# A change to a kernel

A Trainium2 kernel in raw Bass. Each change is traced through the code before it is run; then its result is given, and at the end why.

## The inputs

The reference program's inputs, by name, type and shape:

~~~text
L0_attn_x: float32 [4, 1024, 128]
L0_attn_ln1_g: float32 [128]
L0_attn_ln1_b: float32 [128]
L0_attn_Wq: float32 [128, 1024]
L0_attn_Wk: float32 [128, 1024]
L0_attn_Wv: float32 [128, 1024]
L0_attn_Wo: float32 [1024, 128]
L0_attn_ln2_g: float32 [128]
L0_attn_ln2_b: float32 [128]
L0_attn_Wf1: float32 [128, 512]
L0_attn_Wf2: float32 [512, 128]
L0_ffn_w1_w: float32 [512, 128]
L0_ffn_w1_s: float32 [512]
L0_ffn_w2_w: float32 [512, 128]
L0_ffn_w2_s: float32 [512]
L0_ffn_h1_w: float32 [512, 512]
L0_ffn_h1_s: float32 [512]
L0_ffn_h2_w: float32 [512, 512]
L0_ffn_h2_s: float32 [512]
L0_ffn_w3_w: float32 [128, 512]
L0_ffn_w3_s: float32 [128]
~~~

## The kernel

This version passes the check below. Parts that the changes do not touch are left out, as marked.

~~~python
from contextlib import ExitStack
import concourse.bass as bass
from concourse import mybir
P = 128
ALU = mybir.AluOpType
ACT = mybir.ActivationFunctionType
F32 = mybir.dt.float32
F32R = mybir.dt.float32r
EPS_LN = 1e-5
EPS_DEN = 1e-6
TILE = 512
Q = TILE // P
PAIR = ("A", "B")
class Steps:
    def __init__(self, sem, base, names):
        assert len(set(names)) == len(names)
        self.sem, self.base, self.names = sem, base, names
        self.at = {name: n + 1 for n, name in enumerate(names)}
        self.next = 0
    def step(self, name):
        assert self.names[self.next % len(self.names)] == name, (name, self.names[self.next % len(self.names)])
        self.next += 1
        return self.sem, 1
    def done(self, name, i, back=0):
        return self.sem, i * len(self.names) + (self.base + self.at[name] - back * len(self.names))
    def end(self, iterations):
        return self.base + iterations * len(self.names)
class Ring:
    def __init__(self, jobs, size, loop=True):
        self.place, self.before = {}, {}
        for n, job in enumerate(jobs):
# ... lines 32 to 40 left out
class Banks:
    def __init__(self, jobs, loop=True):
        self.bank = {job: bank for job, bank, _, _ in jobs}
        self.prior = {}
        for n, (job, bank, _, _) in enumerate(jobs):
            same = [k for k, j in enumerate(jobs) if j[1] == bank]
# ... lines 47 to 51 left out
        if job in self.prior:
            steps, name, back = self.prior[job]
            eng.wait_ge(*steps.done(name, i, back))
# ... lines 55 to 63 stand in the diff
    NB = t["L0_attn_x"].shape[0]
    NT = NTOK // TILE
    NI = NT // 2
    SUP = NT // NB
# ... lines 68 to 76 stand in the diff
    def sb(stack, name, shape, dt=F32):
        return stack.enter_context(nc.sbuf_tensor(name, shape, dt))
    def view(dram):
        return dram.rearrange("(n q p) d -> n p q d", q=Q, p=P)
    with ctx:
        ident = sb(ctx, "ident", [P, P])
        mask = sb(ctx, "mask", [P, 4, P])
        wh = sb(ctx, "wh", [P, WCOLS], F32R)
        wl = sb(ctx, "wl", [P, WCOLS], F32R)
        fh = sb(ctx, "fh", [P, 2 * DH_], F32R)
        fl = sb(ctx, "fl", [P, 2 * DH_], F32R)
        wah = sb(ctx, "wah", [P, 4 * DA], F32R)
        wal = sb(ctx, "wal", [P, 4 * DA], F32R)
        NV = 4 * KT + 5
        sc = sb(ctx, "sc", [P, NV])
        s3 = sb(ctx, "s3", [P, 1])
        affine = sc[:, NV - 4:NV]
        spare = sb(ctx, "spare", [P, 5])
        power = sb(ctx, "power", [P, Q])
        x1_d = nc.dram_tensor("x1_scratch", (NTOK, D), F32).ap()
        y_d = nc.dram_tensor("y_scratch", (NTOK, D), F32).ap()
# ... lines 98 to 120 stand in the diff
            gate = [sb(s, f"gate{k}", [P, TILE]) for k in range(NS)]
            yf = [sb(s, f"yf{u}", [P, TILE]) for u in PAIR]
            xo = [sb(s, f"xo{u}", [P, Q, D]) for u in PAIR]
            bst = [sb(s, f"bst{u}", [P, Q, 6]) for u in PAIR]
# ... lines 125 to 130 stand in the diff
            axp = sb(s, "axp", [P, Q, D])
            axc = sb(s, "axc", [P, Q, D])
            axn = sb(s, "axn", [P, Q, D])
            ahh = [sb(s, f"ahh{h}", [P, TILE // 2], F32R) for h in range(2)]
            ahl = [sb(s, f"ahl{h}", [P, TILE // 2], F32R) for h in range(2)]
            ahf = sb(s, "ahf", [P, TILE // 2])
            qf = [sb(s, f"qf{h}", [P, PR, TILE // 2]) for h in range(2)]
            kt_ = [sb(s, f"kt{k}", [P, DA]) for k in range(2)]
            vt = [sb(s, f"vt{k}", [P, H, HW]) for k in range(2)]
            kf = sb(s, "kf", [P, PR, P])
            am = sb(s, "am", [P, 4, 4, P])
            state = sb(s, "state", [P, PR, PW])
            ot = sb(s, "ot", [P, H, DH])
            oh = sb(s, "oh", [P, PR, TILE // 2], F32R)
            ol = sb(s, "ol", [P, PR, TILE // 2], F32R)
            NE = 2
            ee = [sb(s, f"ee{k}", [P, TILE]) for k in range(NE)]
            rr = [sb(s, f"rr{k}", [P, TILE]) for k in range(NE)]
            den = sb(s, "den", [P, 3, 6])
            rden = sb(s, "rden", [P, 3, 6])
            ayf = sb(s, "ayf", [P, TILE])
            ay = sb(s, "ay", [P, Q, D])
            axs = sb(s, "axs", [P, Q, D])
            abst = sb(s, "abst", [P, Q, 6])
# ... lines 155 to 167 stand in the diff
        plan = []
        def phase(iterations, **names):
            steps = {e: Steps(sems[e], base[e], names.get(e, [])) for e in ENG}
            for e in ENG:
                base[e] = steps[e].end(iterations)
            plan.append(steps)
            return steps
# ... lines 175 to 193 stand in the diff
                pool.append(f"lo_{name}")
            def layer(name, u):
                for m in range(KT):
                    if name == "L1" and tern:
                        pe.extend([f"g{u}{m}", f"v{u}{m}"])
# ... lines 199 to 205 left out
            def stats(u):
                dve.extend([f"st{u}", f"ag{u}", f"ve{u}", f"xn{u}"])
# ... lines 208 to 212 left out
            seq = LAYERS[kind]
# ... lines 214 to 218 left out
            for k, name in enumerate(seq[1:-1]):
# ... lines 220 to 227 left out
            pe.extend(["W3B", "yTA", "yTB"])
            act.append("yB")
            dve.extend(["resA", "resB"])
            pro_dve = [f"{n}{u}" for u in PAIR for n in ("st", "ag", "ve", "xn")] + [f"hi_n{u}" for u in PAIR]
            pro_pool = [f"rs{u}" for u in PAIR] + [f"lo_n{u}" for u in PAIR]
            pro = phase(1, pe=["nTA", "nTB"], act=["hfA", "hfB"], dve=pro_dve, pool=pro_pool)
            loop = phase(NI, pe=pe, act=act, dve=dve, pool=pool)
            A, V = loop["act"], loop["dve"]
            jobs, n = [], 0
            for name in pe:
                if name[:2] == "nT":
                    jobs.append((name, 6, A, "hf" + name[2]))
                elif name[:2] == "yT":
                    jobs.append((name, 7, V, "res" + name[2]))
                else:
                    if name[:2] == "W3":
# ... lines 244 to 246 left out
                    elif name[0] == "v":
                        by = (V, "mul" + name[1:])
                    else:
                        by = (A, "gelu_" + name)
# ... lines 251 to 257 stand in the diff
            lists = {}
            for part in ("pro", "loop"):
                pe, act, dve, pool, phis, jobs, count = [], [], [], [], [], [], {"P": 0, "O": 0}
# ... lines 261 to 264 left out
                def phi(name):
                    phis.append(name)
                    job("P", name, "act", f"r_{name}")
                    act.extend([f"e_{name}", f"r_{name}"])
                    dve.append(f"phi_{name}")
                def kv(c):
                    for h in range(2):
                        phi(f"K{c}{h}")
                    for h in range(2):
                        job("P", f"V{c}{h}", "act", f"v{c}{h}")
                        act.append(f"v{c}{h}")
                def norm(h):
                    job("P", f"nT{h}", "act", f"hf{h}")
                    act.append(f"hf{h}")
                    dve.extend([f"hh{h}", f"hl{h}"])
# ... lines 280 to 342 left out
            for part, its in (("pro", 1), ("loop", NT)):
                pe, act, dve, pool, phis, jobs = lists[part]
                X = phase(its, pe=pe, act=act, dve=dve, pool=pool)
# ... lines 346 to 351 left out
        attn = attention_plan()
        ffn2 = ffn_plan("plain")
        ffn3 = ffn_plan("ternary")
        ffn1.update(n=0, ln=x_in, res=x_in, dst=x1_d, hi=wh, lo=wl, gain=None)
        ffn2.update(n=1, ln=y_d, res=xs_d, dst=x2_d, hi=fh, lo=fl, gain=(affine[:, 2:3], affine[:, 3:4]))
        ffn3.update(n=2, ln=x2_d, res=x2_d, dst=out, hi=wh, lo=wl, gain=None)
# ... lines 358 to 387 stand in the diff
                        sp.wait_ge(*V.done(f"res{U}", i, 1))
                        sp.dma_start(xres[u][:, :, :], res[i * 2 + u]).then_inc(in_res[u], 16)
                    for u, U in enumerate(PAIR):
                        sp.wait_ge(*V.done(f"res{U}", i))
                        sp.dma_start(dst[i * 2 + u], xo[u][:, :, :]).then_inc(out_x[u], 16)
                for u in range(2):
                    sp.wait_ge(out_x[u], 16 * NI * (n + 1) + 16)
            ffn_dma(ffn1)
            all_before(sp, attn["pro"])
            sp.dma_start(ax[:, :, :], view(x1_d)[0]).then_inc(in_ax, 16)
            L = attn["loop"]
            all_before(sp, L)
            with sp.Fori(0, NT) as i:
                sp.wait_ge(*L["dve"].done("xp", i, 1))
                sp.dma_start(ax[:, :, :], view(x1_d)[(i + 1) % NT]).then_inc(in_ax, 16)
                sp.wait_ge(*L["pool"].done("ys", i, 1))
                sp.dma_start(axr[:, :, :], view(x1_d)[i]).then_inc(in_ar, 16)
                sp.wait_ge(*L["dve"].done("y", i))
                sp.dma_start(view(y_d)[i], ay[:, :, :]).then_inc(out_y, 16)
                sp.wait_ge(*L["pool"].done("ys", i))
                sp.dma_start(view(xs_d)[i], axs[:, :, :]).then_inc(out_xs, 16)
            sp.wait_ge(out_y, 16 * NT + 16)
            sp.wait_ge(out_xs, 16 * NT + 16)
# ... lines 411 to 413 left out
        def _(pe):
            def transposes(dst, sources, steps, name):
                for k, src in enumerate(sources):
# ... lines 417 to 436 stand in the diff
                all_before(pe, L)
# ... lines 438 to 444 stand in the diff
                    ins.then_inc(*L["pe"].step(name))
                def norm(u, U, i):
                    pe.wait_ge(*L["dve"].done(f"xn{U}", i))
                    banks.wait_empty(pe, f"nT{U}", i)
                    transposes(ps[banks.bank[f"nT{U}"]], [xn[u][:, q, :] for q in range(Q)], L["pe"], f"nT{U}")
                def first(u, U, i):
                    hi_in, lo_in = (a[u][:, :].rearrange("p (k n) -> p k n", k=1) for a in (nh, nl))
                    pe.wait_ge(*L["pool"].done(f"lo_n{U}", i, 1))
                    for m in range(KT):
                        if kind == "ternary":
                            product(f"g{U}{m}", i, lambda k: W1 + m * P, hi_in, lo_in, [0])
                            product(f"v{U}{m}", i, lambda k: W2 + m * P, hi_in, lo_in, [0])
                        else:
                            product(f"L1{U}{m}", i, lambda k: m * P, hi_in, lo_in, [0])
                def hidden(name, before, off, src, u, U, i):
                    pe.wait_ge(*L["pool"].done(f"lo_{before}{U}{KT - 1}", i))
                    for m in range(KT):
                        product(f"{name}{U}{m}", i, lambda k: off + k * DH_ + m * P, ah[u][src], al[u][src], range(KT))
# ... lines 463 to 469 stand in the diff
                    if kind == "ternary":
                        hidden("H1", "L1", H1, 0, 0, "A", i)
                        norm(1, "B", i)
                        hidden("H1", "L1", H1, 0, 1, "B", i)
                        hidden("H2", "H1", H2, 1, 0, "A", i)
                        hidden("H2", "H1", H2, 1, 1, "B", i)
                        last("H2", W3, 0, 0, "A", i)
                        last("H2", W3, 0, 1, "B", i)
                    else:
                        last("L1", DH_, 0, 0, "A", i)
                        norm(1, "B", i)
                        last("L1", DH_, 0, 1, "B", i)
                    for u, U in enumerate(PAIR):
                        pe.wait_ge(*L["act"].done(f"y{U}", i))
# ... lines 484 to 489 stand in the diff
                X["banks"].wait_empty(pe, name, i)
                return ps[X["banks"].bank[name]]
            def three(b, pairs, name, X):
                parts = [p_ for wh_, wl_, mh, ml in pairs for p_ in ((wh_, mh), (wl_, mh), (wh_, ml))]
                for n, (w, m) in enumerate(parts):
                    ins = nc.tensor.matmul(b, w, m, start=(n == 0), stop=(n == len(parts) - 1))
# ... lines 496 to 500 left out
            def keys_values(X, c, i):
                own = slice((c % 2) * P, (c % 2 + 1) * P)
                lh, ll = ahh[c // 2][:, own], ahl[c // 2][:, own]
                for w, kind in ((1, "K"), (2, "V")):
                    for h in range(2):
                        cols = slice(w * DA + h * TILE, w * DA + (h + 1) * TILE)
                        three(bank(X, f"{kind}{c}{h}", i)[:, :], [(lh, ll, wah[:, cols], wal[:, cols])], f"{kind}{c}{h}", X)
            def queries(X, name, i):
                h, j = int(name[0]), int(name[1])
                b = bank(X, f"Q{name}", i)
                for n in range(2):
                    cols = slice((2 * j + n) * P, (2 * j + n + 1) * P)
                    three(b[:, n * 2 * P:(n + 1) * 2 * P], [(wah[:, cols], wal[:, cols], ahh[h][:, :], ahl[h][:, :])],
# ... lines 514 to 519 left out
            def scores(X, c, j, i):
# ... lines 521 to 525 left out
                for n in range(4):
                    p, cols = 4 * j + n, slice(n * P, (n + 1) * P)
                    ia = nc.tensor.matmul(ba[:, cols], kf[0:DH, p, :], qf[c // 2][0:DH, p, own], start=True, stop=True)
                    ib = nc.tensor.matmul(bb[:, cols], kf[DH:P, p, :], qf[c // 2][DH:P, p, own], start=True, stop=True)
                ia.then_inc(*X["pe"].step(f"S{c}a{j}"))
                ib.then_inc(*X["pe"].step(f"S{c}b{j}"))
# ... lines 532 to 542 left out
            with pe.Fori(0, NT) as i:
                for c in C:
# ... lines 545 to 568 left out
                    for g, (p0, p1) in enumerate(OG):
# ... lines 570 to 574 left out
                        ins.then_inc(*L["pe"].step(f"D{c}{g}"))
# ... lines 576 to 580 left out
                    if c % 2:
                        pe.wait_ge(*L["dve"].done(f"ol{c}1", i))
                        three(bank(L, f"WO{c // 2}", i)[:, 0:2 * P],
                              [(wah[:, 3 * DA + p * P:3 * DA + (p + 1) * P], wal[:, 3 * DA + p * P:3 * DA + (p + 1) * P],
                                oh[:, p, :], ol[:, p, :]) for p in range(PR)], f"WO{c // 2}", L)
# ... lines 586 to 591 left out
        def _(act):
            def ffn_act(f):
                G, L = f["pro"], f["loop"]
                tern = f["kind"] == "ternary"
# ... lines 596 to 602 left out
                        last = max(j for j in range(len(f["splits"])) if j % NF == k)
                        act.wait_ge(*L["pool"].done("lo_" + f["splits"][last], i, 1))
                def normalised(dst, src):
# ... lines 606 to 612 stand in the diff
                all_before(act, L)
                def norm(u, U, i):
                    act.wait_ge(*L["pe"].done(f"nT{U}", i))
                    slot_free(f"n{U}", i)
                    normalised(slot(f"n{U}")[:, :], ps[f["banks"].bank[f"nT{U}"]][:, :]).then_inc(*L["act"].step(f"hf{U}"))
                def silu(U, i):
                    for m in range(KT):
# ... lines 620 to 626 left out
                        nc.scalar.activation(gate[k % NS][:, :], ps[f["banks"].bank[f"g{U}{m}"]][:, :], ACT.Silu,
                                             scale=sc[:, m:m + 1]).then_inc(*L["act"].step(f"silu{U}{m}"))
                def gelu(name, scale, U, i):
                    for m in range(KT):
                        act.wait_ge(*L["pe"].done(f"{name}{U}{m}", i))
                        slot_free(f"{name}{U}{m}", i)
                        s_ = sc[:, scale + m:scale + m + 1] if scale is not None else 1.0
                        nc.scalar.activation(slot(f"{name}{U}{m}")[:, :], ps[f["banks"].bank[f"{name}{U}{m}"]][:, :],
                                             ACT.Gelu, scale=s_).then_inc(*L["act"].step(f"gelu_{name}{U}{m}"))
                def evacuate(u, U, i):
                    act.wait_ge(*L["pe"].done(f"W3{U}", i))
                    act.wait_ge(*L["pe"].done(f"yT{U}", i, 1))
                    nc.scalar.activation(yf[u][:, :], ps[f["banks"].bank[f"W3{U}"]][:, :], ACT.Identity,
                                         scale=s3[:, 0:1] if tern else 1.0).then_inc(*L["act"].step(f"y{U}"))
                with act.Fori(0, NI) as i:
                    if tern:
# ... lines 643 to 645 left out
                        gelu("H1", 2 * KT, "A", i)
                        norm(1, "B", i)
                        gelu("H1", 2 * KT, "B", i)
                        gelu("H2", 3 * KT, "A", i)
                        gelu("H2", 3 * KT, "B", i)
                        evacuate(0, "A", i)
                    else:
                        gelu("L1", None, "A", i)
                        gelu("L1", None, "B", i)
                        norm(0, "A", i)
# ... lines 656 to 661 stand in the diff
                k, src = X["phis"].place[name], ps[X["banks"].bank[name]]
                if X["phis"].prior(name):
                    last, back = X["phis"].prior(name)
                    act.wait_ge(*X["dve"].done(f"phi_{last}", i, back))
                act.wait_ge(*X["pe"].done(name, i))
                nc.scalar.activation(ee[k][:, :], src[:, :], ACT.Exp).then_inc(*X["act"].step(f"e_{name}"))
                nc.scalar.activation(rr[k][:, :], src[:, :], ACT.Relu).then_inc(*X["act"].step(f"r_{name}"))
            def norm(X, h, i):
# ... lines 670 to 672 left out
                nc.scalar.activation(ahf[:, :], ps[X["banks"].bank[f"nT{h}"]][:, 0:2 * P], ACT.Identity,
                                     scale=affine[:, 0:1], bias=affine[:, 1:2]).then_inc(*X["act"].step(f"hf{h}"))
            def keys_values(X, c, i):
                for h in range(2):
                    exp_relu(X, f"K{c}{h}", i)
                if X["loop"]:
                    act.wait_ge(*X["pe"].done(f"D{(c - 2) % Q}2", i, 1 if c in (1,) else 0))
                for h in range(2):
                    act.wait_ge(*X["pe"].done(f"V{c}{h}", i))
                    nc.scalar.copy(vt[c % 2][:, h * H // 2:(h + 1) * H // 2, 0:DH],
                                   ps[X["banks"].bank[f"V{c}{h}"]][:, :].rearrange("p (h d) -> p h d", d=DH))\
                        .then_inc(*X["act"].step(f"v{c}{h}"))
            def transposed_keys(X, c, i):
                for j in range(2):
                    act.wait_ge(*X["pe"].done(f"KT{c}{j}", i))
                    nc.scalar.copy(kf[:, 4 * j:4 * j + 4, :],
                                   ps[X["banks"].bank[f"KT{c}{j}"]][:, :].rearrange("p (k n) -> p k n", n=P))\
# ... lines 690 to 698 left out
            with act.Fori(0, NT) as i:
                for c in C:
# ... lines 701 to 710 left out
                    for j in range(2):
# ... lines 712 to 714 left out
                        nc.scalar.copy(oh[:, 4 * j:4 * j + 4, (c % 2) * P:(c % 2 + 1) * P],
                                       ps[L["banks"].bank[f"OT{c}{j}"]][:, :].rearrange("p (k n) -> p k n", n=P))\
                            .then_inc(*L["act"].step(f"oh{c}{j}"))
                    if c % 2:
# ... lines 719 to 722 left out
                        nc.scalar.copy(ayf[:, h * 2 * P:(h + 1) * 2 * P], ps[L["banks"].bank[f"WO{h}"]][:, 0:2 * P])\
# ... lines 724 to 727 left out
        def _(dve):
            S = setup["dve"]
            nc.vector.memset(power[:, 0:1], -0.5).then_inc(pe_did, PRIME)
            nc.vector.memset(power[:, 1:2], -0.5).then_inc(act_did, PRIME)
            nc.vector.memset(power[:, 2:3], -0.5).then_inc(pool_did, PRIME)
            nc.vector.memset(power[:, 3:4], -0.5).then_inc(dve_did, PRIME)
            for k, s_ in enumerate((*out_x, out_y, out_xs)):
# ... lines 735 to 758 stand in the diff
                loads = n * (NI + 1)
                def stats(u, U, X, i, arrived):
                    dve.wait_ge(in_ln[u], arrived)
                    for q in range(Q):
                        ins = nc.vector.bn_stats(bst[u][:, q, :], xln[u][:, q, :])
# ... lines 764 to 775 left out
                    for q in range(Q):
                        ins = nc.vector.tensor_scalar(xn[u][:, q, :], xln[u][:, q, :], bag[u][:, q, 0:1],
                                                      rs[u][:, q:q + 1], ALU.subtract, ALU.mult)
# ... lines 779 to 785 stand in the diff
                    dve.wait_ge(*G["act"].done(f"hf{U}", 0))
                    leading(G, f"n{U}", full[u], nh[u][:, :], 0)
                all_before(dve, L)
# ... lines 789 to 801 left out
                def gated(u, U, i):
                    dve.wait_ge(*L["pe"].done(f"W3{U}", i, 1))
                    for m in range(KT):
# ... lines 805 to 809 left out
                        nc.vector.scalar_tensor_tensor(slot(f"L1{name}")[:, :], ps[f["banks"].bank[f"v{name}"]][:, :],
                                                       sc[:, KT + m:KT + m + 1], gate[k % NS][:, :], ALU.mult, ALU.mult)\
                            .then_inc(*L["dve"].step(f"mul{name}"))
                        dve.wait_ge(*L["dve"].done(f"mul{name}", i))
                        leading(L, f"L1{name}", slot(f"L1{name}"), ah[u][0][:, m, :], i)
                def activated(name, dst, reader, back, u, U, i):
                    dve.wait_ge(*L["pe"].done(reader, i, back))
                    for m in range(KT):
# ... lines 818 to 823 stand in the diff
                        else:
                            activated("L1", 0, f"W3{U}", 1, u, U, i)
                        stats(u, U, L, i, i * 16 + 16 * (loads + 2))
                    norm(0, "A", i)
                    if tern:
                        activated("H1", 1, f"H2A{KT - 1}", 1, 0, "A", i)
                        norm(1, "B", i)
                        activated("H1", 1, f"H2B{KT - 1}", 1, 1, "B", i)
                        activated("H2", 0, f"H1A{KT - 1}", 0, 0, "A", i)
                        activated("H2", 0, f"H1B{KT - 1}", 0, 1, "B", i)
                    else:
                        norm(1, "B", i)
                    for u, U in enumerate(PAIR):
                        dve.wait_ge(*L["pe"].done(f"yT{U}", i))
                        dve.wait_ge(in_res[u], i * 16 + 16 * (n * NI + 1))
                        dve.wait_ge(out_x[u], i * 16 + 16 * (n * NI + 1))
                        nc.vector.tensor_tensor(xo[u][:, :, :], ps[f["banks"].bank[f"yT{U}"]][:, :].rearrange("p (q d) -> p q d", d=D),
                                                xres[u][:, :, :], ALU.add).then_inc(*L["dve"].step(f"res{U}"))
            ffn_dve(ffn1)
            G, L = attn["pro"], attn["loop"]
# ... lines 844 to 846 left out
            def phi(X, name, i):
                if name[0] == "Q":
                    h, j = int(name[1]), int(name[2])
                    dst = qf[h][:, 2 * j:2 * j + 2, :]
                    if X["loop"] and j == 0:
                        dve.wait_ge(*X["pe"].done(f"O{2 * h + 1}2", i, h))
                else:
                    c, h = int(name[1]), int(name[2])
                    dst = kt_[c % 2][:, h * TILE:(h + 1) * TILE]
                    if X["loop"] and h == 0:
                        dve.wait_ge(*X["pe"].done(f"D{(c - 2) % Q}2", i, 1 if c == 1 else 0))
# ... lines 858 to 871 left out
            def once(X, i):
# ... lines 873 to 878 left out
                for q in range(Q):
                    ins = nc.vector.tensor_scalar(axp[:, q, :], ax[:, q, :], abag[:, q, 0:1], ar1[:, q:q + 1],
                                                  ALU.subtract, ALU.mult)
                ins.then_inc(*X["dve"].step("xp"))
            def twice(X, i):
# ... lines 884 to 887 left out
                for q in range(Q):
                    ins = nc.vector.tensor_scalar(axn[:, q, :], axp[:, q, :], ar2[:, q:q + 1], None, ALU.mult)
                ins.then_inc(*X["dve"].step("xn"))
            def norm(X, h, i):
# ... lines 892 to 896 left out
                nc.vector.tensor_tensor(ahl[h][:, :], ahf[:, :], ahh[h][:, :].bitcast(F32), ALU.subtract)\
                    .then_inc(*X["dve"].step(f"hl{h}"))
            def masked(X, c, j, i):
                for g in ("a", "b"):
                    dve.wait_ge(*X["pe"].done(f"S{c}{g}{j}", i))
                    nc.vector.tensor_tensor(am[:, 2 * j + (g == "b"), :, :],
                                            ps[X["banks"].bank[f"S{c}{g}{j}"]][:, :].rearrange("p (h n) -> p h n", n=P),
                                            mask[:, :, :], ALU.mult).then_inc(*X["dve"].step(f"am{c}{g}{j}"))
            all_before(dve, G)
            for k in range(2):
                nc.vector.memset(vt[k][:, :, DH:DH + 1], 1.0)
                nc.vector.memset(vt[k][:, :, DH + 1:DH + 2], 0.0)
            stats(G, 0)
            once(G, 0)
            twice(G, 0)
# ... lines 912 to 919 left out
            all_before(dve, L)
            with dve.Fori(0, NB) as b_:
                nc.vector.memset(state[:, :, :], 0.0)
                with dve.Fori(0, SUP) as s_:
                    i = b_ * SUP + s_
                    for c in C:
# ... lines 926 to 929 left out
                        for g, (p0, p1) in enumerate(OG):
                            nh_ = 2 * (p1 - p0)
                            src = ps[L["banks"].bank[f"O{c}{g}"]][:, 0:nh_ * HW].rearrange("p (h w) -> p h w", w=HW)
                            dve.wait_ge(*L["pe"].done(f"O{c}{g}", i))
                            small(L, f"dm{c}{g}", i, nc.vector.tensor_scalar(den[:, g, 0:nh_], src[:, :, DH], EPS_DEN, None, ALU.max))
# ... lines 935 to 944 left out
                        for g, (p0, p1) in enumerate(OG):
                            src = ps[L["banks"].bank[f"D{c}{g}"]][:, 0:(p1 - p0) * PW].rearrange("p (k w) -> p k w", w=PW)
                            dve.wait_ge(*L["pe"].done(f"D{c}{g}", i))
                            for name, rows, cols in (("sa", slice(0, DH), slice(0, HW)), ("sb", slice(DH, P), slice(HW, PW))):
                                nc.vector.tensor_tensor(state[rows, p0:p1, cols], src[rows, :, cols], state[rows, p0:p1, cols],
# ... lines 950 to 952 left out
                        for j in range(2):
                            dve.wait_ge(*L["act"].done(f"oh{c}{j}", i))
                            own = slice((c % 2) * P, (c % 2 + 1) * P)
                            nc.vector.tensor_tensor(ol[:, 4 * j:4 * j + 4, own],
                                                    ps[L["banks"].bank[f"OT{c}{j}"]][:, :].rearrange("p (k n) -> p k n", n=P),
                                                    oh[:, 4 * j:4 * j + 4, own].bitcast(F32), ALU.subtract)\
# ... lines 959 to 966 left out
                    nc.vector.tensor_tensor(ay[:, :, :], ps[L["banks"].bank["yT"]][:, :].rearrange("p (q d) -> p q d", d=D),
                                            axc[:, :, :], ALU.add).then_inc(*L["dve"].step("y"))
            ffn_dve(ffn2)
            ffn_dve(ffn3)
        @block.gpsimd
# ... lines 972 to 981 stand in the diff
                                    pattern=[[0, 4], [1, P]], channel_multiplier=-1).then_inc(*S.step("mask"))
            def ffn_pool(f):
                G, L = f["pro"], f["loop"]
                tern = f["kind"] == "ternary"
                def rest(X, name, src, hi, dst, i):
                    pool.wait_ge(*X["dve"].done(f"hi_{name}", i))
                    nc.gpsimd.tensor_tensor(dst, src[:, :], hi.bitcast(F32), ALU.subtract)\
                        .then_inc(*X["pool"].step(f"lo_{name}"))
# ... lines 990 to 996 stand in the diff
                    rest(G, f"n{U}", full[u], nh[u][:, :], nl[u][:, :], 0)
                all_before(pool, L)
                def slot(name):
                    return full[f["splits"].index(name) % NF]
                def layer(name, dst, u, U, i):
                    for m in range(KT):
                        rest(L, f"{name}{U}{m}", slot(f"{name}{U}{m}"), ah[u][dst][:, m, :], al[u][dst][:, m, :], i)
                def norm(u, U, i):
                    rest(L, f"n{U}", slot(f"n{U}"), nh[u][:, :], nl[u][:, :], i)
                with pool.Fori(0, NI) as i:
                    for u, U in enumerate(PAIR):
# ... lines 1008 to 1010 left out
                    if tern:
                        layer("H1", 1, 0, "A", i)
                        norm(1, "B", i)
                        layer("H1", 1, 1, "B", i)
                        layer("H2", 0, 0, "A", i)
                        layer("H2", 0, 1, "B", i)
                    else:
                        norm(1, "B", i)
            ffn_pool(ffn1)
            G, L = attn["pro"], attn["loop"]
            def root(X, name, after, dst, src, i):
                pool.wait_ge(*X["dve"].done(after, i))
                nc.gpsimd.tensor_tensor(dst[:, :], src[:, :], power[:, :], ALU.pow).then_inc(*X["pool"].step(name))
            all_before(pool, G)
            root(G, "r1", "ve", ar1, av, 0)
            root(G, "r2", "v3", ar2, av3, 0)
            all_before(pool, L)
            with pool.Fori(0, NT) as i:
                root(L, "r1", "ve", ar1, av, i)
                root(L, "r2", "v3", ar2, av3, i)
                pool.wait_ge(*L["dve"].done("y", i))
                pool.wait_ge(in_ar, i * 16 + 16)
                pool.wait_ge(out_xs, i * 16 + 16)
# ... lines 1034 to 1053 stand in the diff
    return got.results[0]["out_0"]
~~~

## The check

Each version is built for the chip and then run in the instruction-level simulator with its race detector on. The run must end, and the outputs must be finite and agree with the reference within bounds. A version can fail by a data race, a semaphore race, a deadlock, NaN or inf, wrong values, a read of memory that it has not written, or a refusal by the build. The simulator fills memory that was never written with NaN and refuses most reads of bytes that still belong to an earlier tile. The race detector takes semaphore waits and drains, with what follows from them, as order. Queue order serves between TensorE's matmuls and transposes, except in the row-tile case below; on another engine it does not order a compute instruction's write after an earlier compute instruction's read, whatever the distance. It also counts as data races, when nothing orders them, two engines on one PSUM bank and 32-partition quadrant, reads included; two matmuls from different row tiles of one tiling mode into one bank and quadrant; and two Pool instructions in which different Q7 cores both read or both write the same 16 partitions, the cores being counted from each operand's start partition. A wait on an engine's compute instruction covers its earlier compute instructions. Most reads of SBUF or PSUM bytes last written under another tensor's name are refused, padding included.

## Change 1, to the kernel above

~~~diff
--- before.py
+++ after.py
@@ -55,9 +55,9 @@
 def build_kernel(nc, t, out):
     x_in = t["L0_attn_x"].rearrange("b t d -> (b t) d")
     NTOK, D = x_in.shape
-    DH_ = t["L0_ffn_h1_w"].shape[0]
+    DH_ = t["plain"].shape[1] // 2
     KT = DH_ // P
-    DA = t["L0_attn_Wq"].shape[1]
+    DA = t["attn"].shape[2]
     DH = 64
     H = DA // DH
     PR = H // 2
@@ -68,9 +68,12 @@
     HW = DH + 2
     PW = 2 * HW
     OG = [(0, 3), (3, 6), (6, 8)]
-    assert D == P and NTOK % (2 * TILE) == 0 and H == 16 and KT == 4 and t["L0_attn_Wf1"].shape[1] == DH_
+    assert D == P and NTOK % (2 * TILE) == 0 and H == 16 and KT == 4
     W1, W2, H1, H2, W3 = 0, DH_, 2 * DH_, 2 * DH_ + KT * DH_, 2 * DH_ + 2 * KT * DH_
     WCOLS = W3 + DH_
+    assert t["ternary"].shape == (P, WCOLS)
+    PIECES = [(W1, H1), (H1, H1 + 2 * DH_), (H1 + 2 * DH_, H2), (H2, H2 + 2 * DH_), (H2 + 2 * DH_, W3), (W3, WCOLS)]
+    NPC = len(PIECES)
     ctx = ExitStack()
     def sem(name):
         return ctx.enter_context(nc.semaphore(name))
@@ -98,23 +101,16 @@
         xs_d = nc.dram_tensor("xs_scratch", (NTOK, D), F32).ap()
         x2_d = nc.dram_tensor("x2_scratch", (NTOK, D), F32).ap()
         ps = [ctx.enter_context(nc.psum_tensor(f"ps{b}", [P, TILE], F32)) for b in range(8)]
-        with ExitStack() as s:
-            st1 = sb(s, "st1", [P, KT, D])
-            st2 = sb(s, "st2", [P, KT, D])
-            sh1 = sb(s, "sh1", [P, KT, DH_])
-            sh2 = sb(s, "sh2", [P, KT, DH_])
-            st3 = sb(s, "st3", [P, DH_])
-            sf = sb(s, "sf", [P, 2 * DH_])
-            sa = sb(s, "sa", [P, 4 * DA])
-            vec = sb(s, "vec", [NV, P])
+        stage = sb(ctx, "stage", [P, DA])
+        rest_sum = sb(ctx, "rest_sum", [P, NPC])
+        ones = sb(ctx, "ones", [P, 1])
+        flag = sb(ctx, "flag", [1, 1])
         with ExitStack() as s:
             xln = [sb(s, f"xln{u}", [P, Q, D]) for u in PAIR]
             xres = [sb(s, f"xres{u}", [P, Q, D]) for u in PAIR]
             xn = [sb(s, f"xn{u}", [P, Q, D]) for u in PAIR]
             nh = [sb(s, f"nh{u}", [P, TILE], F32R) for u in PAIR]
             nl = [sb(s, f"nl{u}", [P, TILE], F32R) for u in PAIR]
-            ah = [[sb(s, f"ah{u}{k}", [P, KT, TILE], F32R) for k in range(2)] for u in PAIR]
-            al = [[sb(s, f"al{u}{k}", [P, KT, TILE], F32R) for k in range(2)] for u in PAIR]
             NF = 6
             full = [sb(s, f"full{k}", [P, TILE]) for k in range(NF)]
             NS = 3
@@ -125,6 +121,12 @@
             bag = [sb(s, f"bag{u}", [P, Q, 2]) for u in PAIR]
             ve = [sb(s, f"ve{u}", [P, Q]) for u in PAIR]
             rs = [sb(s, f"rs{u}", [P, Q]) for u in PAIR]
+            with ExitStack() as s2:
+                wst = sb(s2, "wst", [P, WCOLS])
+                sf = sb(s2, "sf", [P, 2 * DH_])
+                junk = sb(s2, "junk", [P, 2 * DH_])
+            ah = [[sb(s, f"ah{u}{k}", [P, KT, TILE], F32R) for k in range(2)] for u in PAIR]
+            al = [[sb(s, f"al{u}{k}", [P, KT, TILE], F32R) for k in range(2)] for u in PAIR]
         with ExitStack() as s:
             ax = sb(s, "ax", [P, Q, D])
             axr = sb(s, "axr", [P, Q, D])
@@ -155,13 +157,15 @@
             abag = sb(s, "abag", [P, Q, 2])
             av, ar1, av1, av2, av3, ar2 = (sb(s, f"as{k}", [P, Q]) for k in range(6))
         pe_did, act_did, dve_did, pool_did = sem("pe_did"), sem("act_did"), sem("dve_did"), sem("pool_did")
-        in_w, in_wt, in_v = sem("in_w"), sem("in_wt"), sem("in_v")
+        in_w = [sem(f"in_w{k}") for k in range(NPC)]
+        in_f, in_v = sem("in_f"), sem("in_v")
+        in_a = sem("in_a")
         in_ln = [sem(f"in_ln{u}") for u in PAIR]
         in_res = [sem(f"in_res{u}") for u in PAIR]
         out_x = [sem(f"out_x{u}") for u in PAIR]
         in_ar = sem("in_ar")
         in_ax, out_y, out_xs = sem("in_ax"), sem("out_y"), sem("out_xs")
-        PRIME = 512
+        PRIME = 1024
         ENG = ("pe", "act", "dve", "pool")
         sems = dict(pe=pe_did, act=act_did, dve=dve_did, pool=pool_did)
         base = dict.fromkeys(ENG, PRIME)
@@ -175,19 +179,16 @@
         def all_before(eng, steps):
             for e in ENG:
                 eng.wait_ge(steps[e].sem, steps[e].base)
-        groups = ([(W1, [st1[:, m, :] for m in range(KT)])] + [(W2, [st2[:, m, :] for m in range(KT)])]
-                  + [(H1 + k * DH_, [sh1[:, m, k * P:(k + 1) * P] for m in range(KT)]) for k in range(KT)]
-                  + [(H2 + k * DH_, [sh2[:, m, k * P:(k + 1) * P] for m in range(KT)]) for k in range(KT)]
-                  + [(W3, [st3[:, k * P:(k + 1) * P] for k in range(KT)])])
-        NG = len(groups)
-        setup = phase(1, pe=["vT"] + [f"wT{g}" for g in range(NG)],
-                      dve=["prime", "vec", "const"] + [f"{w}{g}" for g in range(NG) for w in ("hi", "lo")]
-                      + ["fhi", "flo", "ahi", "alo"],
-                      pool=["ones", "ident", "mask1", "mask"])
+        setup = phase(1, pe=["flag"],
+                      act=[f"sum{k}" for k in range(NPC)],
+                      dve=["prime", "s3"] + [f"{w}{k}" for k in range(NPC) for w in ("hi", "lo")] + ["fhi", "flo", "flag"],
+                      pool=["id0", "ident", "ones", "mask1", "mask"])
         LAYERS = {"ternary": ["L1", "H1", "H2", "W3"], "plain": ["L1", "W3"]}
-        def ffn_plan(kind):
+        def ffn_plan(kind, splits_attention=False):
             tern = kind == "ternary"
             pe, act, dve, pool, splits, gates = [], [], [], [], [], []
+            if splits_attention:
+                dve.extend(["ahi", "alo"])
             def split(name):
                 splits.append(name)
                 dve.append(f"hi_{name}")
@@ -251,7 +252,7 @@
                     jobs.append((name, n % 6, *by))
                     n += 1
             return dict(kind=kind, pro=pro, loop=loop, banks=Banks(jobs), splits=splits, gates=gates)
-        ffn1 = ffn_plan("ternary")
+        ffn1 = ffn_plan("ternary", True)
         C = range(Q)
         SG = ("a0", "b0", "a1", "b1")
         def attention_plan():
@@ -358,30 +359,24 @@
         block = ctx.enter_context(nc.Block())
         @block.sync
         def _(sp):
-            for dst, name in ((st1, "w1"), (st2, "w2"), (sh1, "h1"), (sh2, "h2")):
-                sp.dma_start(dst[:, :, :], t[f"L0_ffn_{name}_w"].rearrange("(m p) i -> p m i", p=P)).then_inc(in_wt, 16)
-            sp.dma_start(st3[:, :], t["L0_ffn_w3_w"]).then_inc(in_wt, 16)
-            sp.dma_start(sf[:, 0:DH_], t["L0_attn_Wf1"]).then_inc(in_w, 16)
-            sp.dma_start(sf[:, DH_:2 * DH_].rearrange("p (k n) -> p k n", k=KT),
-                         t["L0_attn_Wf2"].rearrange("(k p) n -> p k n", p=P)).then_inc(in_w, 16)
-            for k, name in enumerate(("w1", "w2", "h1", "h2")):
-                sp.dma_start(vec[k * KT:(k + 1) * KT, :],
-                             t[f"L0_ffn_{name}_s"].rearrange("(m p) -> m p", p=P)).then_inc(in_v, 16)
-            sp.dma_start(vec[4 * KT:4 * KT + 1, :], t["L0_ffn_w3_s"].rearrange("(a p) -> a p", a=1)).then_inc(in_v, 16)
-            for k, name in enumerate(("ln1_g", "ln1_b", "ln2_g", "ln2_b")):
-                sp.dma_start(vec[4 * KT + 1 + k:4 * KT + 2 + k, :],
-                             t[f"L0_attn_{name}"].rearrange("(a p) -> a p", a=1)).then_inc(in_v, 16)
-            for k, name in enumerate(("Wq", "Wk", "Wv")):
-                sp.dma_start(sa[:, k * DA:(k + 1) * DA], t[f"L0_attn_{name}"]).then_inc(in_w, 16)
-            sp.dma_start(sa[:, 3 * DA:4 * DA].rearrange("p (k n) -> p k n", k=PR), t["L0_attn_Wo"].rearrange("(k p) n -> p k n", p=P)).then_inc(in_w, 16)
+            sp.dma_start(sc[:, :], t["vectors"]).then_inc(in_v, 16)
+            for u in range(2):
+                sp.dma_start(xln[u][:, :, :], view(x_in)[u]).then_inc(in_ln[u], 16)
+            for k, (a, b) in enumerate(PIECES):
+                sp.dma_start(wst[:, a:b], t["ternary"][:, a:b]).then_inc(in_w[k], 16)
+            sp.dma_start(sf[:, :], t["plain"]).then_inc(in_f, 16)
             def ffn_dma(f):
                 n, V, PV = f["n"], f["loop"]["dve"], f["pro"]["dve"]
                 src, res, dst = view(f["ln"]), view(f["res"]), view(f["dst"])
-                all_before(sp, f["pro"])
-                for u in range(2):
-                    sp.dma_start(xln[u][:, :, :], src[u]).then_inc(in_ln[u], 16)
+                if n:
+                    all_before(sp, f["pro"])
+                    for u in range(2):
+                        sp.dma_start(xln[u][:, :, :], src[u]).then_inc(in_ln[u], 16)
                 all_before(sp, f["loop"])
                 with sp.Fori(0, NI) as i:
+                    if n == 0:
+                        sp.wait_ge(*V.done("alo", i, 1))
+                        sp.dma_start(stage[:, :], t["attn"][i]).then_inc(in_a, 16)
                     for u, U in enumerate(PAIR):
                         sp.wait_ge(*V.done(f"xn{U}", i, 1))
                         sp.dma_start(xln[u][:, :, :], src[((i + 1) % NI) * 2 + u]).then_inc(in_ln[u], 16)
@@ -417,20 +412,19 @@
                     ins = nc.tensor.transpose(dst[:, k * P:(k + 1) * P], src, ident[:, :])
                 ins.then_inc(*steps.step(name))
             S = setup
-            pe.wait_ge(*S["pool"].done("ident", 0))
-            pe.wait_ge(in_v, 9 * 16)
-            nc.tensor.transpose(ps[7][:, 0:NV], vec[:, :], ident[0:NV, 0:NV]).then_inc(*S["pe"].step("vT"))
-            pe.wait_ge(in_wt, 5 * 16)
-            for g, (_, sources) in enumerate(groups):
-                if g == 7:
-                    pe.wait_ge(*S["dve"].done("vec", 0))
-                if g >= 8:
-                    pe.wait_ge(*S["dve"].done(f"lo{g - 8}", 0))
-                transposes(ps[g % 8], sources, S["pe"], f"wT{g}")
+            pe.wait_ge(*S["pool"].done("ones", 0))
+            pe.wait_ge(*S["act"].done(f"sum{NPC - 1}", 0))
+            nc.tensor.matmul(ps[7][0:1, 0:NPC], ones[:, 0:1], rest_sum[:, :], start=True, stop=True)\
+                .then_inc(*S["pe"].step("flag"))
+            pe.wait_ge(*S["dve"].done("flag", 0))
+            more_bits = pe.value_load(flag[0:1, 0:1].bitcast(mybir.dt.int32))
             def ffn_pe(f):
                 kind, banks, L = f["kind"], f["banks"], f["loop"]
                 G = f["pro"]
-                all_before(pe, G)
+                if f["n"]:
+                    all_before(pe, G)
+                else:
+                    pe.wait_ge(*setup["pool"].done("ident", 0))
                 for u, U in enumerate(PAIR):
                     pe.wait_ge(*G["dve"].done(f"xn{U}", 0))
                     transposes(ps[u], [xn[u][:, q, :] for q in range(Q)], G["pe"], f"nT{U}")
@@ -438,7 +432,7 @@
                 def product(name, i, col, hi_in, lo_in, ks):
                     banks.wait_empty(pe, name, i)
                     b = ps[banks.bank[name]]
-                    parts = [(k, xp_, w) for k in ks for xp_, w in ((hi_in, f["hi"]), (lo_in, f["hi"]), (hi_in, f["lo"]))]
+                    parts = [(k, xp_, w) for k in ks for xp_, w in ((hi_in, f["hi"]), (lo_in, f["hi"]), (hi_in, f["lo"]))[:terms[0]]]
                     for n, (k, x_, w) in enumerate(parts):
                         ins = nc.tensor.matmul(b[:, :], w[:, col(k):col(k) + P], x_[:, k, :],
                                                start=(n == 0), stop=(n == len(parts) - 1))
@@ -463,7 +457,7 @@
                 def last(before, off, src, u, U, i):
                     pe.wait_ge(*L["pool"].done(f"lo_{before}{U}{KT - 1}", i))
                     product(f"W3{U}", i, lambda k: off + k * P, ah[u][src], al[u][src], range(KT))
-                with pe.Fori(0, NI) as i:
+                def iteration(i):
                     first(0, "A", i)
                     first(1, "B", i)
                     norm(0, "A", i)
@@ -484,6 +478,18 @@
                         banks.wait_empty(pe, f"yT{U}", i)
                         transposes(ps[banks.bank[f"yT{U}"]], [yf[u][:, q * P:(q + 1) * P] for q in range(Q)],
                                    L["pe"], f"yT{U}")
+                terms = [3]
+                if kind == "ternary":
+                    with pe.If(more_bits != 0):
+                        with pe.Fori(0, NI) as i:
+                            iteration(i)
+                    with pe.Else():
+                        terms[0] = 2
+                        with pe.Fori(0, NI) as i:
+                            iteration(i)
+                else:
+                    with pe.Fori(0, NI) as i:
+                        iteration(i)
             ffn_pe(ffn1)
             G, L = attn["pro"], attn["loop"]
             def bank(X, name, i):
@@ -606,7 +612,8 @@
                     if f["gain"]:
                         return nc.scalar.activation(dst, src, ACT.Identity, scale=f["gain"][0], bias=f["gain"][1])
                     return nc.scalar.copy(dst, src)
-                all_before(act, G)
+                if f["n"]:
+                    all_before(act, G)
                 for u, U in enumerate(PAIR):
                     act.wait_ge(*G["pe"].done(f"nT{U}", 0))
                     normalised(full[u][:, :], ps[u][:, :]).then_inc(*G["act"].step(f"hf{U}"))
@@ -656,6 +663,12 @@
                         evacuate(0, "A", i)
                         norm(1, "B", i)
                     evacuate(1, "B", i)
+            for k, (a, b) in enumerate(PIECES):
+                act.wait_ge(*setup["dve"].done(f"lo{k}", 0))
+                if k:
+                    act.wait_ge(*setup["act"].done(f"sum{k - 1}", 0))
+                nc.scalar.activation(junk[:, 0:b - a], wl[:, a:b].bitcast(F32), ACT.Abs, accum_out=rest_sum[:, k:k + 1])\
+                    .then_inc(*setup["act"].step(f"sum{k}"))
             ffn_act(ffn1)
             G, L = attn["pro"], attn["loop"]
             def exp_relu(X, name, i):
@@ -735,24 +748,20 @@
                 nc.vector.memset(spare[:, k + 1:k + 2], 0.0).then_inc(s_, 16)
             nc.vector.memset(s3[:, :], 0.0).then_inc(*S.step("prime"))
             dve.wait_ge(*S.done("prime", 0))
-            dve.wait_ge(*setup["pe"].done("vT", 0))
-            nc.vector.tensor_copy(sc[:, :], ps[7][:, 0:NV]).then_inc(*S.step("vec"))
-            dve.wait_ge(*S.done("vec", 0))
-            nc.vector.tensor_scalar(s3[:, :], sc[:, 4 * KT:4 * KT + 1], 0.5, None, ALU.mult).then_inc(*S.step("const"))
-            for g, (col, _) in enumerate(groups):
-                dve.wait_ge(*setup["pe"].done(f"wT{g}", 0))
-                cols = slice(col, col + TILE)
-                nc.vector.tensor_copy(wh[:, cols], ps[g % 8][:, :]).then_inc(*S.step(f"hi{g}"))
-                dve.wait_ge(*S.done(f"hi{g}", 0))
-                nc.vector.tensor_tensor(wl[:, cols], ps[g % 8][:, :], wh[:, cols].bitcast(F32), ALU.subtract)\
-                    .then_inc(*S.step(f"lo{g}"))
-            dve.wait_ge(in_w, 6 * 16)
+            dve.wait_ge(in_v, 16)
+            nc.vector.tensor_scalar(s3[:, :], sc[:, 4 * KT:4 * KT + 1], 0.5, None, ALU.mult).then_inc(*S.step("s3"))
+            for k, (a, b) in enumerate(PIECES):
+                dve.wait_ge(in_w[k], 16)
+                nc.vector.tensor_copy(wh[:, a:b], wst[:, a:b]).then_inc(*S.step(f"hi{k}"))
+                dve.wait_ge(*S.done(f"hi{k}", 0))
+                nc.vector.tensor_tensor(wl[:, a:b], wst[:, a:b], wh[:, a:b].bitcast(F32), ALU.subtract)\
+                    .then_inc(*S.step(f"lo{k}"))
+            dve.wait_ge(in_f, 16)
             nc.vector.tensor_copy(fh[:, :], sf[:, :]).then_inc(*S.step("fhi"))
             dve.wait_ge(*S.done("fhi", 0))
             nc.vector.tensor_tensor(fl[:, :], sf[:, :], fh[:, :].bitcast(F32), ALU.subtract).then_inc(*S.step("flo"))
-            nc.vector.tensor_copy(wah[:, :], sa[:, :]).then_inc(*S.step("ahi"))
-            dve.wait_ge(*S.done("ahi", 0))
-            nc.vector.tensor_tensor(wal[:, :], sa[:, :], wah[:, :].bitcast(F32), ALU.subtract).then_inc(*S.step("alo"))
+            dve.wait_ge(*setup["pe"].done("flag", 0))
+            nc.vector.reduce_sum(flag[:, :], ps[7][0:1, 0:NPC], mybir.AxisListType.X).then_inc(*S.step("flag"))
             def ffn_dve(f):
                 G, L, n = f["pro"], f["loop"], f["n"]
                 tern = f["kind"] == "ternary"
@@ -779,7 +788,8 @@
                     ins.then_inc(*X["dve"].step(f"xn{U}"))
                 def leading(X, name, src, dst, i):
                     nc.vector.tensor_copy(dst, src[:, :]).then_inc(*X["dve"].step(f"hi_{name}"))
-                all_before(dve, G)
+                if n:
+                    all_before(dve, G)
                 for u, U in enumerate(PAIR):
                     stats(u, U, G, 0, 16 * (loads + 1))
                 for u, U in enumerate(PAIR):
@@ -818,6 +828,13 @@
                         dve.wait_ge(*L["act"].done(f"gelu_{name}{U}{m}", i))
                         leading(L, f"{name}{U}{m}", slot(f"{name}{U}{m}"), ah[u][dst][:, m, :], i)
                 with dve.Fori(0, NI) as i:
+                    if n == 0:
+                        cols = bass.ds(i * DA, DA)
+                        dve.wait_ge(in_a, i * 16 + 16)
+                        nc.vector.tensor_copy(wah[:, cols], stage[:, :]).then_inc(*L["dve"].step("ahi"))
+                        dve.wait_ge(*L["dve"].done("ahi", i))
+                        nc.vector.tensor_tensor(wal[:, cols], stage[:, :], wah[:, cols].bitcast(F32), ALU.subtract)\
+                            .then_inc(*L["dve"].step("alo"))
                     for u, U in enumerate(PAIR):
                         if tern:
                             gated(u, U, i)
@@ -972,10 +989,11 @@
         def _(pool):
             S = setup["pool"]
             pool.wait_ge(pool_did, PRIME)
-            nc.gpsimd.memset(ident[:, :], 0.0).then_inc(*S.step("ones"))
-            pool.wait_ge(*S.done("ones", 0))
+            nc.gpsimd.memset(ident[:, :], 0.0).then_inc(*S.step("id0"))
+            pool.wait_ge(*S.done("id0", 0))
             nc.gpsimd.affine_select(out=ident[:, :], in_=ident[:, :], compare_op=ALU.not_equal, fill=1.0, base=0,
                                     pattern=[[-1, P]], channel_multiplier=1).then_inc(*S.step("ident"))
+            nc.gpsimd.memset(ones[:, :], 1.0).then_inc(*S.step("ones"))
             nc.gpsimd.memset(mask[:, :, :], 1.0).then_inc(*S.step("mask1"))
             pool.wait_ge(*S.done("mask1", 0))
             nc.gpsimd.affine_select(out=mask[:, :, :], in_=mask[:, :, :], compare_op=ALU.is_ge, fill=0.0, base=0,
@@ -990,7 +1008,8 @@
                 def rstd(u, U, X, i):
                     pool.wait_ge(*X["dve"].done(f"ve{U}", i))
                     nc.gpsimd.tensor_tensor(rs[u][:, :], ve[u][:, :], power[:, :], ALU.pow).then_inc(*X["pool"].step(f"rs{U}"))
-                all_before(pool, G)
+                if f["n"]:
+                    all_before(pool, G)
                 for u, U in enumerate(PAIR):
                     rstd(u, U, G, 0)
                 for u, U in enumerate(PAIR):
@@ -1034,20 +1053,26 @@
                 nc.gpsimd.tensor_tensor(axs[:, :, :], ay[:, :, :], axr[:, :, :], ALU.add).then_inc(*L["pool"].step("ys"))
             ffn_pool(ffn2)
             ffn_pool(ffn3)
-_INS = ["L0_attn_x", "L0_attn_ln1_g", "L0_attn_ln1_b", "L0_attn_Wq", "L0_attn_Wk", "L0_attn_Wv", "L0_attn_Wo",
-        "L0_attn_ln2_g", "L0_attn_ln2_b", "L0_attn_Wf1", "L0_attn_Wf2", "L0_ffn_w1_w", "L0_ffn_w1_s", "L0_ffn_w2_w",
-        "L0_ffn_w2_s", "L0_ffn_h1_w", "L0_ffn_h1_s", "L0_ffn_h2_w", "L0_ffn_h2_s", "L0_ffn_w3_w", "L0_ffn_w3_s"]
 def kernel(**inputs):
     import numpy as np
     import concourse.bacc as bacc
     from concourse.bass_utils import run_bass_kernel_spmd
     nc = bacc.Bacc("TRN2", target_bir_lowering=False, num_devices=1)
-    arrays, args = {}, {}
-    for name in _INS:
-        a = np.ascontiguousarray(inputs[name])
-        arrays[f"in_{name}"] = a
-        args[name] = nc.dram_tensor(f"in_{name}", a.shape, mybir.dt.from_np(a.dtype), kind="ExternalInput").ap()
-    x = arrays["in_L0_attn_x"]
+    w = {name: np.asarray(a) for name, a in inputs.items()}
+    x = w["L0_attn_x"]
+    def by_partition(a):
+        return a.reshape(-1, P, a.shape[1]).transpose(1, 0, 2).reshape(P, -1)
+    arrays = {
+        "L0_attn_x": x,
+        "ternary": np.concatenate([by_partition(w[f"L0_ffn_{n}_w"].T) for n in ("w1", "w2", "h1", "h2", "w3")], axis=1),
+        "plain": np.concatenate([by_partition(w["L0_attn_Wf1"]), by_partition(w["L0_attn_Wf2"])], axis=1),
+        "attn": np.stack([by_partition(w[f"L0_attn_{n}"]) for n in ("Wq", "Wk", "Wv", "Wo")]),
+        "vectors": np.concatenate([w[f"L0_ffn_{n}_s"].reshape(-1, P).T for n in ("w1", "w2", "h1", "h2", "w3")]
+                                  + [w[f"L0_attn_{n}"].reshape(-1, P).T for n in ("ln1_g", "ln1_b", "ln2_g", "ln2_b")], axis=1),
+    }
+    arrays = {f"in_{name}": np.ascontiguousarray(a) for name, a in arrays.items()}
+    args = {name[3:]: nc.dram_tensor(name, a.shape, mybir.dt.from_np(a.dtype), kind="ExternalInput").ap()
+            for name, a in arrays.items()}
     out = nc.dram_tensor("out_0", x.shape, mybir.dt.from_np(x.dtype), kind="ExternalOutput").ap()
     build_kernel(nc, args, out.rearrange("b t d -> (b t) d"))
     got = run_bass_kernel_spmd(nc, [arrays], core_ids=[0])
~~~

### Trace

1. Hunks in order.
 - Shapes: `DH_` and `DA` come from `plain` and `attn`; `PIECES` and `NPC` = 6 are new.
 - SBUF: the staging scope goes. `stage`, `rest_sum`, `ones`, `flag` are permanent. `wst`, `sf`, `junk` sit in nested `s2`, and `ah`/`al` are allocated after it closes.
 - Semaphores: `in_w` is a list of six, `in_f` and `in_a` are new, `PRIME` is 1024.
 - Step lists: `setup` is rewritten; `ffn1`'s loop gains `ahi`, `alo`.
 - SP: fewer loads; `xln` loads come early; `stage` is loaded per iteration.
 - PE: a flag matmul into `ps[7]`, `value_load`, `If`/`Else` around the loop, `terms`.
 - ACT: six Abs sums. DVE: piecewise split, `flag`, attention split in the loop. Pool: `ones`.
 - `all_before(.., pro)` is dropped for n = 0. The host packs the arrays.

2. Host layouts. `W1, W2, H1, H2, W3` = 0, 512, 1024, 3072, 5120 and WCOLS = 5632. `by_partition(w1.T)` is [128, 512], column m*128+i = w1 row; the removed transposes put the same thing at `m * P`. `h1.T` is [512, 512] and becomes [p, k*512 + out], which is `off + k * DH_ + m * P`. `w3.T` becomes [p, k*128 + o], which is `off + k * P`. Widths 512+512+2048+2048+512 = 5632, so the assert holds. `vectors`: 4*4 + 1 + 4 = 21 = NV, in the old order. `Wo` [1024, 128] becomes [128, 8*128], matching `(k p) n -> p k n`; `attn` is [4, 128, 1024], so DA = 1024.

3. Step order. DVE issues prime, s3, hi0, lo0 … hi5, lo5, fhi, flo, flag, as listed. Pool issues id0, ident, ones, mask1, mask, as listed. ACT issues sum0..sum5, PE flag. `ahi`, `alo` head the ffn1 loop list and are issued first in `with dve.Fori(0, NI)`. In PE, `iteration` is traced twice; `names[self.next % len(self.names)]` wraps, so the second trace matches.

4. Could setup deadlock? ACT sum k waits DVE lo k; PE flag waits Pool `ones` and sum5; DVE flag waits PE flag; PE's `value_load` waits DVE flag. DVE needs only DMA completions before flo. The chain has no cycle, and stats follow flag on DVE.

5. Are the primes safe without the first `all_before`? DVE primes `pe_did`, `act_did`, `pool_did`, `dve_did` in order, by +1024. Pool waits `pool_did, PRIME` first. PE's first increment follows Pool `ones`, which follows the third prime and covers the first two. ACT follows lo0. The DVE waits `prime` itself. Each threshold is thus met by one sequence of increments. Base minus one loop length cannot go negative with 1024. The Trainium skill does not say what limits an increment of 1024 on an engine instruction.

6. Bytes reused: wst 22528 + sf 4096 + junk 4096 = 30720, under `ah`/`al` of 65536. First writers of `ah`/`al` are DVE and Pool in the ffn1 loop. Can they overtake reads of `wst` or writes of `junk`? `all_before(dve, L)` and `all_before(pool, L)` wait for every engine's loop base, which includes sum5 on ACT and flo on DVE. The DMA writes were waited for by DVE through `in_w[k]` and `in_f`. Of the FFN scope the prologue touches only xln, xn, nh, nl, full, bst, bag, ve, rs, all allocated before `s2`. Each `ah` slice is written before PE reads it through `lo_…` waits, so no stale name is read.

7. Space. Permanent: 512+2048+45056+8192+32768 = 88576, plus about 124, plus 4096+32 gives 92828. FFN scope: 5*4096 + 65536 + 12288 + 6144 + 8192 + 320 = 112960. Total 205788, against about 208 KiB usable: about 7 KiB spare. The attention scope is smaller, near 100 KB.

8. Sums on ACT. Piece widths are 1024 five times and 512; `junk` is 1024 wide, so it fits. The WAW on `junk` is closed by `act.wait_ge(*setup["act"].done(f"sum{k - 1}", 0))`. `rest_sum` columns are distinct and written by `accum_out`; the ScalarE activation tables page describes that as an output summed over the free dim. All six are written before the matmul, which waits sum5.

9. Flag. `ones` [128,1] by `rest_sum` [128,6] gives [1,6], in `ps[7][0:1, 0:NPC]`, start=True, so the bits are cleared and data overwritten. DVE `reduce_sum` reads exactly those six after the PE wait; PSUM input to an SBUF output is legal. PE waits `flag` before the load and before any later matmul, so bank 7 is not shared in time with anything. If `wl` is all zero, Abs gives +0, the product is +0, and its int32 bits are 0: two terms. Dropping `(hi_in, f["lo"])` is then exact. Otherwise three terms run. `terms[0]` is 3 while tracing `If`, 2 in `Else`; `start`/`stop` follow `len(parts)`, 2 for ks=[0], 8 for KT. `terms` is fresh per `ffn_pe`, and plain keeps 3.

10. Both branches issue the same `then_inc` names with the same waits, so the other engines see equal counts. How the builder spells `pe.Else()` is not shown and is not guessed at.

11. Prologue of n = 0. `xln` loads go to fresh memory; DVE waits `in_ln[u]` ≥ 16. Pool's `pow` waits `ve`, which covers `power`. PE waits `ident` and `xn`. ACT waits nT, writes full; DVE waits hf; Pool waits hi. Everything has a producer wait. Loop loads at i = 0 follow `all_before(sp, loop)`, hence after the prologue's `xn` reads. `in_ln` thresholds: i=0 wants 32, i=1 48, unchanged.

12. `stage`. SP i=0: `V.done("alo", 0, 1)` lies below the loop base, passes; DMA attn[0]; DVE waits `in_a` ≥ 16, writes wah[0:1024], waits ahi, writes wal. SP i=1 waits alo of trip 0 before overwriting `stage`; DVE wants 32. Only one DMA is in flight, so the DMA page's warning about two transfers on one semaphore does not bite. SP reaches trip i after `res` of trip i-1, which DVE issues before trip i; no cycle. Last trip NI-1 = 3 if NI = 4: cols 3072..4095.

13. Is NI 4? `t["attn"][i]` has four planes and the loop runs NI = NTOK/1024 trips. The printed input shape of `L0_attn_x`, [4, 1024, 128], gives NTOK = 4096. With 4096 tokens all four matrices are split exactly once; another size would leave `wah` unwritten or index past the array.

14. Remaining readers. `sc` and `s3` are read by ACT after `all_before(act, L)`; DVE s3 waited `in_v` and follows a waited `prime`. `wah`/`wal` are read after `all_before(pe, attn["pro"])` or a later base, past the last alo. `mask` is read in attention only. Pool operands all start at partition 0, so each Q7 core stays on its own 16 partitions.

15. Weighing. No printed line gives a race, a cycle or an unwritten read. The riskiest new access is the reuse of `wst`/`junk` bytes as `ah`/`al`, closed by `all_before(dve, L)` and `all_before(pool, L)`. The residual doubt is the builder's `value_load`/`If`/`Else`. The forecast is that the version passes.

Verdict before the run: it passes the check (chance of passing: 80 in 100).

### Result

The version read memory that it had not written, or went out of bounds.

~~~text
RuntimeError: Attempt to read data for sbuf tensor xoA (id: 43) accessed memory that's potentially conflicting with
  - vt0 (line 81, 
~~~

## Trying a fix

The message, cut after its first conflict, says that a read of `xoA` meets bytes of `vt0`. Moving `ah`/`al` behind the other FFN tensors lowered `xoA` from offset 108544, above the attention scope, to 43008..45056. By the printed shapes `vt0` takes 39936..44160 and `vt1` 44160..48384, so they overlap `xoA` and `xoB`. After the last `resA`/`resB` of `ffn1`, SP starts the stores from `xo`. `all_before(dve, G)` waits for compute engines only, so the DVE memsets of `vt` can land before those stores have read. Only SP waits for the final `out_x`. A repair can give DVE that wait, for both halves, before the memsets. Waiting there keeps the new layout; later attention writes follow the `ax` load, which SP issues after its own wait.

~~~diff
--- before.py
+++ after.py
@@ -921,4 +921,6 @@
                                             mask[:, :, :], ALU.mult).then_inc(*X["dve"].step(f"am{c}{g}{j}"))
             all_before(dve, G)
+            for u in range(2):
+                dve.wait_ge(out_x[u], 16 * NI + 16)
             for k in range(2):
                 nc.vector.memset(vt[k][:, :, DH:DH + 1], 1.0)
~~~

Each `out_x` gets 16 as its prime and 16 for each of NI stores, so `16 * NI + 16` means that every store has landed. SP issues them without needing anything later from DVE, so no cycle arises, and further increments come only after `ffn2`'s `res`, behind this wait. No space or step count changes. A race reported only later remains possible; a pass is likely. Chance of passing: 87 in 100.

The patched version passed the check.

The pass confirms that the stores' completion was the missing order; the patched version was not run on a chip. The wait cures the fault for both `xo` buffers and gives up the overlap of the `vt` memsets with those stores. "Only SP waits for the final `out_x`" is false: DVE does so too, in `ffn2`, too late. That later attention writes follow the `ax` load rests on left-out lines.

## Why change 1 failed

A compute engine may overwrite a DMA's source bytes only once its write is ordered after the DMA's completion, in this kernel by a wait for the DMA's full completion count, either its own wait or one that its write is ordered after. The rule rests on the code and on the Trainium skill's page "DMA: Bandwidth & Descriptors", which gives the full semaphore count as the order.

In the passing kernel only the layout protected `xo`. On a chip. The failing order is exposed there too (not run): ones and zeros could reach `x1_d`.

The trace in hindsight. Step 6 compared the new overlap only with `wst`, `sf` and `junk`: "Bytes reused: wst 22528 + sf 4096 + junk 4096 = 30720, under `ah`/`al`". It never asked where the move put the tensors allocated after the old place of `ah`/`al`. Step 7 totalled the two scopes, "The attention scope is smaller, near 100 KB", without offsets, though its sizes were enough to place `xo`.

No step visited the passage from `ffn1` to attention on DVE, where `all_before` loops over `ENG`, which holds pe, act, dve and pool and no DMA. Step 15's "No printed line gives a race, a cycle or an unwritten read" and its choice of riskiest access were therefore wrong. The token count of step 13 did not decide the failing run, and the patched version passed with `t["attn"][i]` unchanged.

To carry over. When allocations are reordered in a scope whose bytes a later scope reuses, recompute the offsets of every tensor that moved. For each new overlap, check that every writer in the later scope is ordered after every use of the old tensor. Where that use is a DMA, a compute engine can get the order from a wait on the DMA's completion semaphore, either its own wait or one that its write is ordered after.
